# A change to a kernel

A Trainium2 kernel in raw Bass. Each change is traced through the code before it is run; then its result is given, and at the end why.

## The inputs

From the reference program:

~~~python
kernel_name = 'mk_xattn_ffn_d1_seqx_r4_3b9cda'
~~~

The reference program's inputs, by name, type and shape:

~~~text
x: float32 [8, 256, 512]
ctx_2048: float32 [8, 256, 512]
mask_Bx1x2048_fk1: float32 [8, 1, 512]
L0_xattn_Wq: float32 [256, 256]
L0_xattn_bq: float32 [256]
L0_xattn_Wk: float32 [256, 256]
L0_xattn_bk: float32 [256]
L0_xattn_Wv: float32 [256, 256]
L0_xattn_bv: float32 [256]
L0_ffn_router_w: float32 [8, 512]
L0_ffn_shared_gate: float32 [352, 512]
L0_ffn_shared_up: float32 [352, 512]
L0_ffn_shared_down: float32 [512, 352]
L0_ffn_w_gate: float32 [8, 352, 512]
L0_ffn_w_up: float32 [8, 352, 512]
L0_ffn_w_down: float32 [8, 512, 352]
~~~

## The kernel

This version passes the check below. Parts that the changes do not touch are left out, as marked.

~~~python
import concourse.bass as bass
from concourse import mybir
from contextlib import ExitStack
F32 = mybir.dt.float32
BF = mybir.dt.bfloat16
HF = mybir.dt.float16
U32 = mybir.dt.uint32
I32 = mybir.dt.int32
ALU = mybir.AluOpType
ACT = mybir.ActivationFunctionType
AX = mybir.AxisListType
B = 8
T = 512
NU = 16
NG = 32
NE = 8
NTILE = 39
NP = 20
NPRE = 3
NX = 53
QP = (0, 1, 0)
KP = (0, 0, 1)
NK = 55
IT = 1 / 8
IW = (128, 128, 96)
class Queue:
    def __init__(self):
        self.items = []
    def at(self, when, emit):
        self.items.append((when, len(self.items), emit))
    def run(self, eng):
        for _, _, emit in sorted(self.items, key=lambda x: x[:2]):
            emit(eng)
class Chain:
    def __init__(self, sem):
        self.sem, self.n = sem, 0
    def step(self, eng, ins):
        ins.then_inc(self.sem, 1)
# ... lines 39 to 45 stand in the diff
    recs = nc.dram_tensor("scr_recs", (NU, 128, 32), F32, kind="Internal").ap()
    xs = nc.dram_tensor("scr_xs", (256 * NP, T), BF, kind="Internal").ap()
    ys = nc.dram_tensor("scr_ys", (128 * NTILE, T), BF, kind="Internal").ap()
    stack = ExitStack()
    with stack:
        def sb(name, shape, dt):
            return stack.enter_context(nc.sbuf_tensor(name, shape, dt))
        def sem(name):
            return stack.enter_context(nc.semaphore(name))
        X = sb("X", [128, 16, T], F32)
        ident = sb("ident", [128, 128], F32)
        identb = sb("identb", [128, 128], BF)
        SW = sb("SW", [128, 4384], F32)
        sgw = SW[:, 0:1440].rearrange("p (k i) -> p k i", k=4)
        suw = SW[:, 1440:2848].rearrange("p (k i) -> p k i", k=4)
        sdw = SW[:, 2848:4384].rearrange("p (k i) -> p k i", k=3)
        YB0 = sb("YB0", [128, 8, T], BF)
        BIG = sb("BIG", [128, 8, 4352], BF)
        big = BIG[:, :, :].rearrange("p e n -> p (e n)")
        QK = big[:, 0:12288].bitcast(HF).rearrange("p (a b c d) -> p a b c d", a=3, b=2, c=4)
        identh = big[:, 12288:12416].bitcast(HF)
        SQ = big[:, 13312:15360].bitcast(F32).rearrange("p (a t) -> p a t", a=2)
        SQW = big[:, 15360:17408].bitcast(F32).rearrange("p (i k c) -> p i k c", i=2, k=2)
        OO = big[:, 17408:17664].bitcast(F32)
        late = big[:, 24576:34816].bitcast(F32)
        VT = late[:, 0:4096].rearrange("p (a b c d) -> p a b c d", a=2, b=4, c=16)
        FB = late[:, 4096:5120].rearrange("p (a t) -> p a t", a=2)
        E = sb("E", [128, 4, 4, T], F32)
        CT = sb("CT", [128, 2, 2, T], F32)
        XN = sb("XN", [128, 2, 2, T], F32)
        WP = sb("WP", [128, 3072], F32)
        WQ = WP[:, 0:1536].rearrange("p (a b c) -> p a b c", a=3, b=2)
        PT = WP[:, 1536:2560].bitcast(HF).rearrange("p (a b c) -> p a b c", a=2, b=2)
        ML = sb("ML", [128, 2, 4, T], F32)
        MB, U, A = ML[:, 0, 0:2, :], ML[:, 0, 2:4, :], ML[:, 1, 0:2, :]
        RB, T1 = ML[:, 1, 2, :], ML[:, 1, 3, :]
        bvB = sb("bvB", [128, 256], F32)
        bqkc = sb("bqkc", [128, 4], F32)
        smc = sb("smc", [128, 32], F32)
        TM = sb("TM", [128, B, 32], F32)
# ... lines 86 to 92 left out
        NMP = sb("NMP", [128, 2, 4, 8], HF)
        NT = sb("NT", [8, 2, T], HF)
# ... lines 95 to 109 left out
        PS = stack.enter_context(nc.psum_tensor("PS", [128, 8, T], F32))
# ... lines 111 to 114 left out
        ZP = ef[:, 1664:1760].bitcast(HF).rearrange("p (r k t) -> p r k t", r=2, k=3)
# ... lines 116 to 120 left out
        HS = WP[:, 0:2048].rearrange("p (r a n) -> p r a n", r=2, a=2)
        HS2 = ML[:, 1, :, :]
        H2 = (3, 0, 1, 2)
        at = [2944]
        def table(shape, dt=F32, rows=128):
            n = 1
            for k in shape:
                n *= k
            v = late[0:rows, at[0]:at[0] + n]
            at[0] += n
            if dt is not F32:
                v = v.bitcast(dt)
            return v if len(shape) == 1 else v.rearrange("p (a b) -> p a b", a=shape[0])
        LG = table([T], rows=8)
        LT, LE = table([4, 8]), table([4, 8])
        LM, LS = table([4]), table([4])
        EQ = table([4, 8])
        OH = [table([16, 8]), table([16, 8])]
        MM, PF, TT, S0, S1, PO = (table([16, 8]) for _ in range(6))
        CM = late[:, at[0] - 512:at[0] - 512 + 8 * NTILE].rearrange("p (a b) -> p a b", b=8)
        NI = table([8], I32)
        TC, I0, I1, BX = (table([8]) for _ in range(4))
        SF = table([16])
        EF = table([NTILE])
        tri, ones = table([128]), table([128])
        rv = rev8[:, :].rearrange("p (o a) -> p o a", o=1).broadcast_to([128, 4, 8])
        cf = CT[:, :, :, :].rearrange("p a b n -> p (a b n)").bitcast(BF)
        xf = XN[:, :, :, :].rearrange("p a b n -> p (a b n)").bitcast(BF)
        XS = [cf[:, 1024 * i:1024 * i + 1024].rearrange("p (a n) -> p a n", a=2) for i in range(2)]
        XT = [cf[:, 2048 + 1024 * i:3072 + 1024 * i].rearrange("p (k n) -> p k n", k=4) for i in range(2)]
        YS = [xf[:, 1024 * i:1024 * i + 1024].rearrange("p (a n) -> p a n", a=2) for i in range(2)]
        HT = [xf[:, 2048 + 768 * i:2816 + 768 * i].rearrange("p (k n) -> p k n", k=3) for i in range(2)]
        HE = E[:, 2, 0, 0:384].bitcast(BF).rearrange("p (a n) -> p a n", a=2)
        GB = E[:, 0, 0:4, :].rearrange("p a t -> p (a t)").bitcast(BF).rearrange("p (a t) -> p a t", a=8)
        def qb(u):
            return (u % 3 - 1) % 3
        s = {n: sem(n) for n in (
# ... lines 158 to 164 stand in the diff
        s_ct = [sem(f"ct{i}") for i in range(2)]
        s_mb = [sem(f"mb{i}") for i in range(2)]
        s_pw = [sem(f"pw{i}") for i in range(2)]
        s_ld = [sem(f"ld{i}") for i in range(3)]
# ... lines 169 to 175 stand in the diff
        pe, act, dve, pool, sp = (Queue() for _ in range(5))
        dch, pch = Chain(s["dch"]), Chain(s["pch"])
        ring, mring = [], []
        for g in range(NG):
            for st in range(4):
                for jj in range(2):
                    ring.append((g / 2 + (st + .5 * jj) * IT, ("x", g, st, jj)))
                    for a in range(2):
                        mring.append((g / 2 - 1 + (st + .1 + .5 * jj + .01 * a) * IT, ("s", g, st, jj, a)))
            ring.append((g / 2 - 1 + 5.75 * IT, ("n", g)))
        for w in range(NU):
            ring += [(w - 3 + 3.75 * IT, ("q", w, 0)), (w - 3 + 4.75 * IT, ("q", w, 1)),
                     (w - 3 + 6.75 * IT, ("k", w, 0)), (w - 3 + 7.75 * IT, ("k", w, 1))]
            mring += [(w - 2 + .75 * IT, ("v", w, 0)), (w - 2 + 2.75 * IT, ("v", w, 1))]
        mring.append((-3 + 3.6 * IT, ("w",)))
        for b in range(B):
            mring.append((2 * b - 3 + 3.7 * IT if b == 0 else 2 * b - 4 + 5.8 * IT, ("f", b)))
        ring.sort()
        mring.sort()
        zi = {name: i for i, (_, name) in enumerate(ring)}
        yi = {name: i for i, (_, name) in enumerate(mring)}
        when_at = {name: t for t, name in ring + mring}
        NRING, NMX = len(ring), len(mring)
        def slot(name):
            return 3 + 2 * (zi[name] % 2)
        def take_slot(e, name):
            if zi[name] >= 2:
                e.wait_ge(s["rc"], zi[name] - 1)
        def take_bank(e, name):
            if yi[name] >= 3:
                e.wait_ge(s["mc"], yi[name] - 2)
        def load_x(b):
            return lambda e: e.dma_start(X[:, 2 * b:2 * b + 2, :], x[b].rearrange("(o p) t -> p o t", p=128))\
                .then_inc(s_x[b], 16)
        def load_source(e, b):
            e.dma_start(CT[:, b % 2, :, :], ctx[b].rearrange("(o p) t -> p o t", p=128)).then_inc(s_ct[b % 2], 16)
        def load_mask(e, b):
            e.dma_start(MB[:, b % 2, :], mask[b:b + 1, :].broadcast_to([128, T])).then_inc(s_mb[b % 2], 16)
# ... lines 214 to 217 left out
        def sp_setup(e):
# ... lines 219 to 226 left out
            e.dma_start(bvB[:, :], bv.broadcast_to([128, 256])).then_inc(s["cst"], 16)
# ... lines 228 to 230 left out
            def f(e):
                if i == 0:
                    e.wait_ge(s["fz"], 1)
                e.dma_start(xs[256 * i:256 * i + 256].rearrange("(a p) t -> p a t", p=128), YB0[:, 0:2, :])\
                    .then_inc(s["fill"], 16)
            return f
        for i in range(NP):
            sp.at(3.27 + .5 * i, fill_slots(i))
        def load_tm(e):
            m8 = mask.rearrange("b (c t) -> b c t", t=32)
            for b in range(B):
                e.dma_start(TM[:, b, :], m8[b:b + 1].broadcast_to([8, 16, 32])).then_inc(s["tm"], 16)
        sp.at(0.3, load_tm)
        for b in range(2, B):
            sp.at(2 * b - 6 + .02, load_x(b))
# ... lines 246 to 249 left out
        sp.at(10.02, load_shared)
        sp.at(-20, sp_setup)
# ... lines 252 to 255 left out
        def pool_setup(e):
# ... lines 257 to 259 left out
            e.memset(OO, 1.0).then_inc(s["oo"], 1)
            e.memset(zero[:, :], 0.0)
            e.memset(identh, 0.0).then_inc(s["id"], 1)
            e.wait_ge(s["id"], 1)
            e.affine_select(out=identh, in_=identh, compare_op=ALU.not_equal, fill=1.0, base=0,
                            pattern=[[-1, 128]], channel_multiplier=1).then_inc(s["id"], 1)
            e.memset(ident[:, :], 0.0).then_inc(s["id"], 1)
            e.wait_ge(s["id"], 3)
            e.affine_select(out=ident[:, :], in_=ident[:, :], compare_op=ALU.not_equal, fill=1.0, base=0,
                            pattern=[[-1, 128]], channel_multiplier=1).then_inc(s["id"], 1)
            e.memset(identb[:, :], 0.0).then_inc(s["id"], 1)
            e.wait_ge(s["id"], 5)
            e.affine_select(out=identb[:, :], in_=identb[:, :], compare_op=ALU.not_equal, fill=1.0, base=0,
                            pattern=[[-1, 128]], channel_multiplier=1).then_inc(s["id"], 1)
            e.iota(iotai[:, :], [[1, NTILE]], base=0, channel_multiplier=0).then_inc(s["id"], 1)
            e.wait_ge(s["id"], 7)
            e.tensor_copy(iotaf[:, :], iotai[:, :]).then_inc(s["id"], 1)
            e.wait_ge(s["id"], 8)
            e.tensor_scalar(rev8[:, :], iotaf[:, 0:8], -1.0, 8.0, ALU.mult, ALU.add).then_inc(s["id"], 1)
            e.memset(VT[:, :, :, :, 16:32], 1.0).then_inc(s["vt1"], 1)
            e.memset(YB0[:, 0:2, :], 0.0).then_inc(s["fz"], 1)
        pool.at(-20, pool_setup)
        def aux_store(e):
            e.wait_ge(s["ax"], 1)
            def q_row(r, p, k):
                e.dma_start(auxq[:, r, :].rearrange("b (c t) -> b c t", t=32), ZP[:, p, k, :]).then_inc(s["axw"], 16)
            def k_row(r, p):
                e.dma_start(auxk[:, r, :].rearrange("b (c t) -> b c t", t=32), ZP[:, p, 2, :]).then_inc(s["axw"], 16)
            q_row(0, 0, 0)
            q_row(1, 1, 0)
            q_row(2, 0, 1)
            q_row(3, 1, 1)
            q_row(4, 0, 1)
            k_row(2, 0)
            k_row(3, 0)
            k_row(4, 1)
            e.dma_start(auxk[:, 0:2, :].rearrange("b r t -> b (r t)"), ef[0:8, 0:512].bitcast(HF))\
                .then_inc(s["axw"], 16)
# ... lines 298 to 316 stand in the diff
            e.wait_ge(s["msk"], 16)
            e.tensor_scalar(Z[:, 0, :], MK[:, :], -1.0, 32000.0, ALU.add, ALU.mult)
            e.tensor_scalar(Z[:, 1, :], MK[:, :], 32000.0, None, ALU.mult)
            dch.step(e, e.tensor_scalar(Z[:, 2, :], MK[:, :], -1.0, 32000.0, ALU.add, ALU.mult))
            dch.step(e, e.tensor_copy(ZP[:, 0, :, :], Z[:, :, :]))
            e.tensor_tensor(ZP[:, 1, :, :], Z[:, :, :], ZP[:, 0, :, :], ALU.subtract).then_inc(s["ax"], 1)
        dve.at(-10.8, dve_aux)
        def norm(n, tA, tP, tB, tN):
            k = 2 if n < 8 else 4
            x0 = 2 * n if n < 8 else 4 * (n - 8)
            def stage_a(e):
                if n < 8:
                    e.wait_ge(s_x[n], 16)
                else:
                    e.wait_ge(s["a"], 4 * (n - 7))
                if n:
                    e.wait_ge(s["lnB"], n)
                for i in range(k):
                    dch.step(e, e.bn_stats(ST6[:, i, :], X[:, x0 + i, :]))
                for i in range(k):
                    ins = e.bn_aggr(MV[:, i, :], ST6[:, i, :])
                dch.step(e, ins)
                e.tensor_scalar(VE[:, 0:k], MV[:, 0:k, 1], 1e-5, None, ALU.add).then_inc(s["lnA"], 1)
            def stage_p(e):
                e.wait_ge(s["lnA"], n + 1)
                if n:
                    e.wait_ge(s["lnB"], n)
                e.tensor_tensor(R0[:, 0:k], VE[:, 0:k], mhalf[:, 0:k], ALU.pow).then_inc(s["lnP"], 1)
            def stage_b(e):
                e.wait_ge(s["lnP"], n + 1)
                if n >= 2:
                    e.wait_ge(s["xn"], n - 1)
                r, t, rr = R0[:, 0:k], RT[:, 0:k], RR[:, n % 2, 0:k]
                dch.step(e, e.tensor_tensor(t, r, r, ALU.mult))
                dch.step(e, e.tensor_tensor(t, t, VE[:, 0:k], ALU.mult))
                dch.step(e, e.tensor_scalar(t, t, -0.5, 1.5, ALU.mult, ALU.add))
                dch.step(e, e.tensor_tensor(rr, r, t, ALU.mult))
                e.scalar_tensor_tensor(NMR[:, n % 2, 0:k], MV[:, 0:k, 0], -1.0, rr, ALU.mult, ALU.mult)\
                    .then_inc(s["lnB"], 1)
            def normalise(e):
                e.wait_ge(s["lnB"], n + 1)
                if n < 8:
                    if n >= 2:
                        e.wait_ge(s["rp"], zi["q", 2 * n - 3, 1] + 1)
                    dst = XN[:, n % 2, :, :]
                else:
# ... lines 363 to 366 left out
                    elif n == 8:
                        e.wait_ge(s["mp"], yi["v", 15, 1] + 1)
                        e.wait_ge(s["rp"], zi["k", 15, 1] + 1)
                    else:
                        e.wait_ge(s["rp"], zi["q", 15, 1] + 1)
# ... lines 372 to 381 left out
        def weight_norms():
            name = ("w",)
            bank = yi[name] % 3
            def squares(e):
# ... lines 386 to 388 left out
                e.activation(SQW[:, 1, :, :], WQ[:, 1, :, :], ACT.Square).then_inc(s["sw2"], 1)
            act.at(-15, squares)
            def mm(e):
                e.wait_ge(s["sw2"], 1)
                e.wait_ge(s["oo"], 1)
# ... lines 394 to 398 left out
                ins.then_inc(s["mp"], 1)
            pe.at(when_at[name], mm)
            def fetch(e):
                e.wait_ge(s["mp"], yi[name] + 1)
                dch.step(e, e.tensor_copy(NQK, PS[:, bank, 0:4]))
                e.tensor_tensor(BB, bqkc[:, :], bqkc[:, :], ALU.mult)
                e.tensor_scalar(NQK[:, 0:2], NQK[:, 0:2], 131072.0, None, ALU.mult).then_inc(s["mc"], 1)
            dve.at(when_at[name] + DA, fetch)
            def base_q(e):
                e.wait_ge(s["mc"], yi[name] + 1)
                pch.step(e, e.tensor_scalar(BB, BB, 512.0, None, ALU.mult))
                pch.step(e, e.tensor_tensor(IQ, NQK[:, 0:2], BB[:, 0:2], ALU.add))
# ... lines 411 to 414 left out
        def balance(b):
# ... lines 416 to 418 left out
            def squares(e):
                e.wait_ge(s_ct[b % 2], 16 * (b // 2 + 1))
                if b >= 2:
                    e.wait_ge(s["mp"], yi["f", b - 2] + 1)
# ... lines 423 to 425 left out
                ins.then_inc(s["sqa"], 1)
            act.at(-14 if b == 0 else when_at[name] - 1.2 * IT, squares)
            def mm(e):
                take_bank(e, name)
                e.wait_ge(s["sqa"], b + 1)
                for kt in range(2):
                    ins = e.matmul(PS[:, bank, 0:1], OO, SQA[:, b % 2, kt:kt + 1], start=(kt == 0), stop=(kt == 1))
                ins.then_inc(s["mp"], 1)
            pe.at(when_at[name], mm)
            def fetch(e):
                e.wait_ge(s["mp"], yi[name] + 1)
                if b:
                    e.wait_ge(s["krd"], b)
                e.tensor_tensor(KN, NQK[:, 2:4], PS[:, bank, 0:1].broadcast_to([128, 2]), ALU.mult)\
                    .then_inc(s["mc"], 1)
            dve.at(when_at[name] + DA, fetch)
            def ratio(e):
                e.wait_ge(s["mc"], yi[name] + 1)
                if b >= 2:
                    e.wait_ge(s["rc"], zi["k", 2 * b - 3, 1] + 1)
                pch.step(e, e.tensor_tensor(KN, KN, BB[:, 2:4], ALU.add))
                pch.step(e, e.tensor_scalar(KN, KN, 1e-30, None, ALU.max))
                pch.step(e, e.tensor_tensor(KN, KN, PW[:, 2:4], ALU.pow))
                e.tensor_tensor(r8, KN, IQ, ALU.mult).then_inc(s["krd"], 1)
            pool.at(when_at[name] + .31 * IT, ratio)
            def invert(e):
                e.wait_ge(s["krd"], b + 1)
                e.reciprocal(sk, r8).then_inc(s["krr"], 1)
            dve.at(when_at[name] + .6 * IT, invert)
            def columns(e):
                e.wait_ge(s["krr"], b + 1)
                e.tensor_tensor(bq, bqkc[:, 0:2], r8, ALU.mult)
                pch.step(e, e.tensor_scalar(sk, sk, 256.0, None, ALU.mult))
                e.tensor_tensor(bk, bqkc[:, 2:4], sk, ALU.mult).then_inc(s["bal"], 1)
            pool.at(when_at[name] + .32 * IT, columns)
        def project_qk(w, i):
            b, o = w // 2, w % 2
            def half(h):
                name = ("qk"[i], w, h)
                cols = slice(256 * h, 256 * h + 256)
                def mm(e):
# ... lines 467 to 474 left out
                    for kt in range(2):
                        src = XN[:, b % 2, kt, cols] if i == 0 else CT[:, b % 2, kt, cols]
                        ins = e.matmul(PS[:, slot(name), 0:256], WQ[:, i, kt, 128 * o:128 * o + 128], src,
                                       start=(kt == 0), stop=(kt == 1))
                    ins.then_inc(s["rp"], 1)
                pe.at(when_at[name], mm)
                def evac(e):
                    e.wait_ge(s["rp"], zi[name] + 1)
                    e.wait_ge(s["bal"], b + 1)
                    if w and h == 0:
                        e.wait_ge(s["fr%d" % i], w)
                    e.activation(FB[:, i, cols], PS[:, slot(name), 0:256], ACT.Identity,
                                 bias=COL[:, b % 2, 4 * i + 2 + o:4 * i + 3 + o],
                                 scale=COL[:, b % 2, 4 * i + o:4 * i + o + 1]).then_inc(s["rc"], 1)
                act.at(when_at[name] + DA, evac)
            half(0)
            half(1)
        def split_part(w, i):
            b = w // 2
            name = ("qk"[i], w, 1)
            chain = pch if w or i else dch
            t1 = T1[:, :] if w or i else ef[:, 7168:7680]
            fr, pt = s["fr%d" % i], s["pt%d" % i]
            z = zero[:, 0:1].broadcast_to([128, T])
            def split(e):
                e.wait_ge(s["rc"], zi[name] + 1)
                e.wait_ge(s_mb[b % 2], 16 * (b // 2 + 1))
                if w == 0:
                    e.wait_ge(s["id"], 1)
                if w:
                    e.wait_ge(pt, w)
                    e.wait_ge(s_pw[i], 48 * w)
                    e.wait_ge(s["pt%d" % (1 - i)], w + i)
                e.tensor_tensor(t1, FB[:, i, :], MB[:, b % 2, :], ALU.mult).then_inc(fr, 1)
                e.wait_ge(fr, w + 1)
                chain.step(e, e.tensor_tensor(PT[:, i, 0, :], t1, z, ALU.add))
                e.tensor_tensor(PT[:, i, 1, :], t1, PT[:, i, 0, :], ALU.subtract).then_inc(pt, 1)
            (pool if w or i else dve).at(when_at[name] + .4 * IT, split)
            def write(e):
                e.wait_ge(pt, w + 1)
                for m in range(3):
                    e.dma_start(prt[w, i, :, 16 * m:16 * m + 16, :], PT[:, i, (QP, KP)[i][m], :]).then_inc(s_pw[i], 16)
            sp.at(when_at[name] + 1.7 * IT, write)
        def load_unit(w):
            b = w // 2
            def emit(e):
                e.wait_ge(s_pw[0], 48 * (w + 1))
# ... lines 522 to 533 stand in the diff
            def part(j):
                name = ("v", w, j)
                st = 2 * half + j
                bank = yi[name] % 3
                def mm(e):
                    take_bank(e, name)
                    if j == 0:
                        e.wait_ge(s_ct[b % 2], 16 * (b // 2 + 1))
                        if w == 0:
                            e.wait_ge(s["w2"], 16)
                    for kt in range(2):
                        ins = e.matmul(PS[:, bank, 0:256], CT[:, b % 2, kt, 128 * st:128 * st + 128],
                                       WQ[:, 2, kt, :], start=(kt == 0), stop=(kt == 1))
                    ins.then_inc(s["mp"], 1)
                pe.at(when_at[name], mm)
                def evac(e):
                    e.wait_ge(s["mp"], yi[name] + 1)
                    if w == 0 and j == 0:
                        e.wait_ge(s["cst"], 32)
                    if b >= 2:
                        e.wait_ge(s["av"], 16 * (b - 1))
                    e.tensor_tensor(VT[:, b % 2, st, :, 0:16], PS[:, bank, 0:256].rearrange("p (h d) -> p h d", d=16),
                                    bvB[:, :].rearrange("p (h d) -> p h d", d=16), ALU.add).then_inc(s["mc"], 1)
                dve.at(when_at[name] + DA, evac)
                def scale(e):
                    e.wait_ge(s["mc"], yi[name] + 1)
                    v = VT[:, b % 2, st, :, 0:16]
                    m = smc[:, 4 * b + st:4 * b + st + 1].rearrange("p (a c) -> p a c", a=1).broadcast_to([128, 16, 16])
                    e.tensor_tensor(v, v, m, ALU.mult).then_inc(s["vs"], 1)
                pool.at(when_at[name] + .4 * IT, scale)
            part(0)
            part(1)
        def load_ctx(b):
            def emit(e):
                e.wait_ge(s["mp"], yi["v", 2 * b - 3, 1] + 1)
                e.wait_ge(s["rp"], zi["k", 2 * b - 3, 1] + 1)
                load_source(e, b)
                e.wait_ge(s["pt0"], 2 * b - 2)
                e.wait_ge(s["pt1"], 2 * b - 2)
                load_mask(e, b)
            sp.at(when_at["v", 2 * b - 3, 1] + .4 * IT, emit)
        def scores_max(g):
            u, j0 = g // 2, 2 * (g % 2)
            for tt in range(4):
                for jj in range(2):
                    for a in range(2):
                        name = ("s", g, tt, jj, a)
# ... lines 581 to 587 stand in the diff
                        def mx(e, tt=tt, jj=jj, a=a, name=name):
                            e.wait_ge(s["mp"], yi[name] + 1)
                            c = 4 * tt + 2 * a + jj
                            e.tensor_reduce(MX[:, g % 2, c:c + 1], PS[:, yi[name] % 3, :], AX.X, ALU.max)\
                                .then_inc(s["mc"], 1)
                        pe.at(when_at[name], mm)
                        dve.at(when_at[name] + DA, mx)
            last = ("s", g, 3, 1, 1)
            def split(e):
                e.wait_ge(s["mc"], yi[last] + 1)
                if g >= 2:
                    e.wait_ge(s["rp"], zi["n", g - 2] + 1)
                top = MX[:, g % 2, :].rearrange("p (t a j) -> p t a j", t=4, a=2)
                p = NMP[:, g % 2, :, :].rearrange("p t (a q j) -> p t a q j", a=2, q=2)
                dch.step(e, e.tensor_scalar(p[:, :, :, 0, :], top, -1 / 32768, None, ALU.mult))
                e.scalar_tensor_tensor(p[:, :, :, 1, :], top, -1 / 32768, p[:, :, :, 0, :], ALU.mult, ALU.subtract)\
                    .then_inc(s["nm"], 1)
            dve.at(when_at[last] + DA + .001 * IT, split)
            name = ("n", g)
            turned = PS[0:8, slot(name), :].bitcast(HF)
            def turn(e):
                take_slot(e, name)
                e.wait_ge(s["nm"], g + 1)
                if g == 0:
                    e.wait_ge(s["id"], 2)
                for tt in range(4):
                    ins = e.transpose(turned[:, 128 * tt:128 * tt + 128], NMP[:, g % 2, tt, :], identh)
                ins.then_inc(s["rp"], 1)
            pe.at(when_at[name], turn)
            def evac(e):
                e.wait_ge(s["rp"], zi[name] + 1)
                if g >= 2:
                    e.wait_ge(s_nl[g % 2], 32 * (g // 2))
                e.activation(NT[:, g % 2, :], turned[:, 0:T], ACT.Copy).then_inc(s["rc"], 1)
# ... lines 622 to 628 stand in the diff
            sp.at(when_at[name] + .3 * IT, place)
        def attend(g):
            u, j0, b = g // 2, 2 * (g % 2), g // 4
            t0 = g / 2
            for st in range(4):
                for jj in range(2):
                    name = ("x", g, st, jj)
                    def mm(e, st=st, jj=jj, name=name):
                        if st == 0 and jj == 0:
                            e.wait_ge(s_nl[g % 2], 32 * (g // 2 + 1))
                        take_slot(e, name)
                        for a in range(2):
                            rows = slice(64 * a, 64 * a + NK)
                            ins = e.matmul(PS[:, slot(name) + a, :],
                                           QK[rows, qb(u), 1, j0 + jj, 128 * st:128 * st + 128],
                                           QK[rows, qb(u), 0, j0 + jj, :], start=True, stop=True)
                        ins.then_inc(s["rp"], 1)
                    pe.at(when_at[name], mm)
                    def ex(e, st=st, jj=jj, name=name):
                        e.wait_ge(s["rp"], zi[name] + 1)
                        if 4 * g + st >= 4:
                            e.wait_ge(s["av"], 4 * g + st - 3)
                        elif st == 0 and jj == 0:
                            e.wait_ge(s["axw"], 10 * 16)
                            e.wait_ge(s["pt0"], 1)
                        e.activation(E[:, st, 2 * jj:2 * jj + 2, :], PS[:, slot(name):slot(name) + 2, :], ACT.Exp,
                                     scale=1 / 1024).then_inc(s["rc"], 1)
                    act.at(when_at[name] + DA, ex)
                def av(e, st=st):
                    e.wait_ge(s["rc"], zi["x", g, st, 1] + 1)
                    if st == 0:
                        if g:
                            e.wait_ge(s["ave"], g)
                        else:
                            e.wait_ge(s["vt1"], 1)
                        if g % 4 == 0:
                            e.wait_ge(s["vs"], 4 * (b + 1))
# ... lines 666 to 669 left out
                    ins.then_inc(s["av"], 1)
                pe.at(t0 + (st + 1.25) * IT, av)
            def evac(e):
                e.wait_ge(s["av"], 4 * g + 4)
                if g >= 2:
                    e.wait_ge(s_u[g % 2], 16 * (g // 2))
                e.activation(U[:, g % 2, :], PS[:, AVB, :], ACT.Copy).then_inc(s["ave"], 1)
            act.at(t0 + 4.6 * IT, evac)
            def move(e):
                e.wait_ge(s["ave"], g + 1)
                e.dma_start(usc[u, g % 2], U[:, g % 2, :]).then_inc(s_u[g % 2], 16)
            sp.at(t0 + 5.2 * IT, move)
        def finish_unit(u):
            b, o = u // 2, u % 2
            t0 = u + 1 + 6 / 32
            def read(e):
                e.wait_ge(s_u[0], 16 * (u + 1))
                e.wait_ge(s_u[1], 16 * (u + 1))
                if u:
                    e.wait_ge(s["rr"], u)
                src = usc[u].rearrange("g (h d) t -> (g h) d t", d=32)
                e.dma_start(SM[:, :], src[:, 16, :].rearrange("h (c t) -> h c t", t=32)).then_inc(s["sr"], 16)
                if u == 0:
                    e.wait_ge(s["ax"], 1)
                if u >= 2:
                    e.wait_ge(s["a"], u - 1)
                e.dma_start(A[:, u % 2, :], src[:, 0:16, :]).then_inc(s_ua[u % 2], 16)
            sp.at(t0 + 5 / 32, read)
            def recip(e):
                e.wait_ge(s["sr"], 16 * (u + 1))
                if u:
                    e.wait_ge(s["rw"], 16 * u)
                if u == 0:
                    e.wait_ge(s["tm"], 16 * B)
                dch.step(e, e.reciprocal(RC[:, :], SM[:, :]))
                e.tensor_tensor(RC[:, :], RC[:, :], TM[:, b, :], ALU.mult).then_inc(s["rr"], 1)
            dve.at(t0 + 14.9 / 32, recip)
# ... lines 707 to 725 stand in the diff
        norm(0, -12, -13, -11, -11)
        norm(1, -1.5, -1.45, -1.4, -1.35)
        for b in range(2, B):
            norm(b, 2 * b - 5 + .70, 2 * b - 5 + .75, 2 * b - 4 + .31, 2 * b - 4 + .40)
        for w in range(NU):
            project_qk(w, 0)
            project_qk(w, 1)
            split_part(w, 0)
            split_part(w, 1)
            project_v(w)
            load_unit(w)
        for b in range(2, B):
            load_ctx(b)
        for g in range(NG):
            scores_max(g)
            attend(g)
        for u in range(NU):
            finish_unit(u)
        seq = [("T", 0, 0), ("T", 0, 1), ("T", 1, 0), ("G", 0, 2), ("T", 1, 1), ("G", 0, 0), ("T", 2, 0), ("R", 0),
               ("G", 1, 2), ("T", 2, 1), ("T", 3, 0), ("R", 1), ("T", 3, 1), ("G", 2, 2), ("R", 2), ("G", 3, 2), ("R", 3),
               ("G", 0, 1), ("C",), ("G", 1, 0), ("G", 1, 1)]
        seq += [("D", 0, nt) for nt in range(NPRE)] + [("G", 2, 0), ("G", 2, 1), ("G", 3, 0), ("G", 3, 1)]
        last = [("D", blk, nt) for blk in range(4) for nt in range(4)][NPRE:]
        guq = [q for q in seq if q[0] in "TG"]
        gi = {q: i for i, q in enumerate(guq)}
        tq = {q: i for i, q in enumerate([q for q in guq if q[0] == "T"])}
        hq = {q: i for i, q in enumerate([q for q in guq if q[0] == "G"])}
        dq = {q: i for i, q in enumerate([q for q in seq + last if q[0] in "RDC"])}
        ndq = len(dq) - len(last)
        tuse = {blk: gi["T", blk, 1] for blk in range(4)}
        base, dt_ = 17.0, 1 / 32
        tb = base + len(seq) * dt_ + 1
        def when(item):
            if item in last:
                return tb + NP + 2.1 + last.index(item) * 2.5
            if item in (("R", 3), ("C",)):
                return base + (seq.index(item) + 1.2) * dt_
            return base + seq.index(item) * dt_
        def wait_pair(e, q):
            i = gi[q] - 2
            if i >= 0:
                p = guq[i]
                if p[0] == "T":
# ... lines 769 to 771 left out
        def bc(ap, n=4):
            return ap.rearrange("p (a o) -> p a o", o=1).broadcast_to([128, n, 8])
        def turn_block(blk, j):
            item = ("T", blk, j)
            pair = 2 * (gi[item] % 2)
            def mm(e):
                if blk == 0 and j == 0:
                    e.wait_ge(s["mc"], NMX)
                    e.wait_ge(s["rc"], NRING)
# ... lines 781 to 795 left out
        def shared_gate_up(blk, it):
# ... lines 797 to 800 left out
                def f(e):
                    if c == 0 and k == 0:
                        wait_pair(e, item)
                        e.wait_ge(s["te"], 2 * (blk + 1))
                        if blk == 0:
                            e.wait_ge(s["sw"], 48)
                    wide = w + 8 if it == 2 and c == 0 else w
                    ins = e.matmul(PS[0:wide, pair + c, :], (sgw, suw)[c][:, k, 128 * it:128 * it + wide],
                                   yT[blk][:, k, :], start=(k == 0), stop=(k == 3))
                    if c == 1 and k == 3:
                        ins.then_inc(s["gu"], 1)
# ... lines 812 to 815 left out
            def tanh(e):
# ... lines 817 to 825 left out
                else:
                    e.wait_ge(s_pw[0], 48 * NU)
                    e.wait_ge(s_pw[1], 48 * NU)
                e.activation(TH[0:w, hq[item] % 2, :], PS[0:w, pair, :], ACT.Tanh, scale=0.5).then_inc(s["th"], 1)
            act.at(when(item) + .5 * dt_, tanh)
            def hidden(e):
                e.wait_ge(s["th"], hq[item] + 1)
                if it == 2:
                    e.wait_ge(s["lg"], blk + 1)
                    if blk == 0:
                        e.wait_ge(s["pt0"], NU)
                        e.wait_ge(s["pt1"], NU)
                    else:
                        e.wait_ge(s["a"], NU - 1 if blk == 1 else NU)
                    dst = HS2[0:w, H2[blk], :]
                else:
# ... lines 842 to 844 left out
                    else:
                        e.wait_ge(s["rp"], NRING)
                        e.wait_ge(s["mp"], NMX)
                        e.wait_ge(s_pw[0], 48 * NU)
                        dst = HS[0:w, blk, it, :]
                e.scalar_tensor_tensor(dst, TH[0:w, hq[item] % 2, :], 1.0, PS[0:w, pair + 1, :],
                                       ALU.add, ALU.mult).then_inc(s["h"], 1)
            dve.at(when(item) + .7 * dt_, hidden)
        def router(blk):
# ... lines 854 to 866 left out
            def top2(e):
# ... lines 868 to 875 left out
                dch.step(e, e.tensor_reduce(LS, LE, AX.X, ALU.add))
                dch.step(e, e.reciprocal(LS, LS))
                dch.step(e, e.tensor_tensor(LE, LE, bc(LS), ALU.mult))
                for c in range(2):
# ... lines 880 to 885 left out
                    if c == 0:
                        dch.step(e, e.scalar_tensor_tensor(LE, OH[0][:, t, :], -2.0, LE, ALU.mult, ALU.add))
            tr = when(("T", 2, 1)) + .7 * dt_ if blk == 0 else when(item) + .1 * dt_
# ... lines 889 to 893 left out
        def route():
# ... lines 895 to 897 left out
            def total(e):
                e.tensor_tensor(MM, OH[0], OH[1], ALU.add).then_inc(s["M"], 1)
# ... lines 900 to 909 left out
            def slots(e):
# ... lines 911 to 916 left out
                def running(src, a, b, n):
                    d = 1
                    while d < n:
                        dst = a if src is not a else b
                        e.tensor_copy(dst[:, 0:d], src[:, 0:d])
                        st(e, e.tensor_tensor(dst[:, d:n], src[:, d:n], src[:, 0:n - d], ALU.add))
                        src = dst
                        d *= 2
                    return src
                s_ = running(TT, S0, S1, 16)
                e.tensor_scalar(NI, s_[:, 15, :], 127.0, None, ALU.add)
# ... lines 928 to 933 left out
                st(e, e.tensor_tensor(PO, PO, PF, ALU.add))
                st(e, e.tensor_tensor(PO, PO, BX.rearrange("p (o a) -> p o a", o=1).broadcast_to([128, 16, 8]),
                                      ALU.add))
                for i in range(2):
                    st(e, e.tensor_tensor(OH[i], OH[i], PO, ALU.mult))
                    st(e, e.tensor_reduce(SF, OH[i], AX.X, ALU.add))
                    st(e, e.tensor_copy(SL[:, i, :], SF))
                st(e, e.tensor_tensor(CM, bc(iotaf[:, :], NTILE),
                                      inc.rearrange("p (o a) -> p o a", o=1).broadcast_to([128, NTILE, 8]),
                                      ALU.is_ge))
                st(e, e.tensor_reduce(EF, CM, AX.X, ALU.add))
# ... lines 945 to 963 left out
        def shared_down(blk, nt):
# ... lines 965 to 984 left out
            def evac(e):
# ... lines 986 to 988 left out
                e.scalar_tensor_tensor(acc, PS[:, bank, :], 0.5, acc, ALU.mult, ALU.add).then_inc(s["de"], 1)
            dve.at(when(item) + .7 * dt_, evac)
        def add_base(blk):
            def f(e):
                e.wait_ge(s["xn"], 8 + blk + 1)
                for nt in range(4):
                    ins = e.tensor_tensor(X[:, 4 * blk + nt, :], X[:, 4 * blk + nt, :], Y[blk % 2][:, nt, :], ALU.add)
                ins.then_inc(s["ba"], 1)
            return f
        def narrow(blk):
            def f(e):
                e.wait_ge(s["xn"], 8 + blk + 1)
                if blk == 0:
                    e.wait_ge(s["fill"], 16 * NP)
                if blk == 2:
                    e.wait_ge(s["pt0"], NU)
                    e.wait_ge(s["pt1"], NU)
                if blk == 3:
                    e.wait_ge(s["ave"], NG)
                    e.wait_ge(s_u[0], 16 * NU)
                    e.wait_ge(s_u[1], 16 * NU)
                e.activation(YBF[blk], Y[blk % 2], ACT.Copy).then_inc(s["yb"], 1)
            return f
        for q in seq + last:
            if q[0] == "T":
# ... lines 1014 to 1024 left out
        norm(10, 14.80, 14.85, 15.10, when(("T", 0, 1)) + .6 * dt_)
        t0 = when(("G", 0, 0))
        norm(11, t0 + .8 * dt_, t0 + .85 * dt_, t0 + .9 * dt_, when(("G", 1, 2)) + .56 * dt_)
        act.at(when(("T", 0, 1)) + .55 * dt_, narrow(0))
        act.at(when(("T", 1, 1)) + .55 * dt_, narrow(1))
# ... lines 1030 to 1033 left out
        pool.at(t0 + .9 * dt_, add_base(2))
        pool.at(t0 + .95 * dt_, add_base(3))
        def early_expert(i):
            def f(e):
                if i <= 2:
                    e.wait_ge(s["rp"], zi["x", 31 if i else 29, 3, 1] + 1)
                if i == 3:
                    e.wait_ge(s["rc"], zi["k", 15, 1] + 1)
                if i >= 5:
                    e.wait_ge(s["av"], 4 * NG)
                load_expert(i)(e)
            return f
        for i in range(7):
            pool.at(15.3 if i == 0 else 16.95 + i / 1000 if i < 4 else t0 + (.86 + i / 1000) * dt_, early_expert(i))
        expert, regs = {}, []
        def load_slots(j):
            def f(e):
                if j == 0:
                    e.wait_ge(s["sc"], 16 * 32)
                    e.wait_ge(s["ba"], 3)
                    e.wait_ge(s["yb"], 3)
                    e.wait_ge(s["gu"], tuse[2] + 1)
                if j >= 2:
                    e.wait_ge(s["xt"], j - 1)
                e.dma_start(XS[j % 2], xs[256 * j:256 * j + 256].rearrange("(a p) t -> p a t", p=128))\
                    .then_inc(s_xs[j % 2], 16)
            sp.at(tb + j - 1.5, f)
# ... lines 1061 to 1081 left out
        def gate_up(j, a):
# ... lines 1083 to 1113 left out
            def hidden(e):
# ... lines 1115 to 1120 left out
                e.scalar_tensor_tensor(HE[:, a, 0:352], TH[:, a, 0:352], 1.0, PS[:, 2 * a + 1, 0:352],
                                       ALU.add, ALU.mult).then_inc(s["h2"], 1)
# ... lines 1123 to 1148 left out
        def down(j, a):
# ... lines 1150 to 1170 left out
            if a == 1 or r == NTILE - 1:
# ... lines 1172 to 1175 left out
                sp.at(tb + j + 1.9, store)
# ... lines 1177 to 1184 left out
        def gather(i, c):
            n = 2 * i + c
            def f(e):
                if n == 0:
                    e.wait_ge(s_ys[0], 8 * NP)
                    e.wait_ge(s_ys[1], 8 * NP)
                    e.wait_ge(s["h"], len(hq))
                if n >= 8:
                    e.wait_ge(s["ga"], n - 7)
                e.indirect_dma_start(GB[:, n % 8, :], None, ys,
                                     bass.IndirectOffsetOnAxis(ap=SL[:, c, i:i + 1], axis=0)).then_inc(s_g[n % 8], 16)
            pool.at(te + n, f)
            def add(e):
# ... lines 1198 to 1202 left out
                e.scalar_tensor_tensor(X[:, i, :], GB[:, n % 8, :], M8[:, i, c:c + 1], X[:, i, :],
                                       ALU.mult, ALU.add).then_inc(s["ga"], 1)
            dve.at((when(("D", i // 4, i % 4)) + .5 if i >= NPRE else when(last[0]) + .1 + .1 * i) + .05 * c, add)
            if c:
# ... lines 1207 to 1209 left out
                sp.at(te + n + .7, store)
# ... lines 1211 to 1213 left out
        sp.at(1000, lambda e: e.wait_ge(s["out"], 16 * 16))
        block = stack.enter_context(nc.Block())
        @block.sync
        def _(eng):
            sp.run(eng)
# ... lines 1219 to 1230 left out
def kernel(**inputs):
# ... lines 1232 to 1238 left out
    def rows(w):
        return c(w.T.reshape(-1, 128, w.shape[0]).transpose(1, 0, 2))
    def down(w):
        t = np.zeros((384, w.shape[0]), w.dtype)
        t[:352] = w.T
        return t.reshape(3, 128, w.shape[0]).transpose(1, 0, 2).reshape(128, -1)
    mask = a["mask_Bx1x2048_fk1"].reshape(8, 512)
    arrays = {
# ... lines 1247 to 1249 left out
        "maskc": c(mask.reshape(32, 128).T),
        "wqkv": c(np.stack([rows(a[p + n]) for n in ("Wq", "Wk", "Wv")], axis=1)),
        "bqk": c(np.concatenate([a[p + "bq"].reshape(2, 128).T, a[p + "bk"].reshape(2, 128).T], axis=1)),
# ... lines 1253 to 1260 left out
    args = {n: nc.dram_tensor(f"in_{n}", v.shape, mybir.dt.from_np(v.dtype), kind="ExternalInput").ap()
            for n, v in arrays.items()}
    out = nc.dram_tensor("out_0", (8, 256, 512), F32, kind="ExternalOutput").ap()
# ... lines 1264 to 1266 left out
~~~

## The check

Each version is built for the chip and then run in the instruction-level simulator with its race detector on. The run must end, and the outputs must be finite and agree with the reference within bounds. A version can fail by a data race, a semaphore race, a deadlock, NaN or inf, wrong values, a read of memory that it has not written, or a refusal by the build. The simulator fills memory that was never written with NaN and refuses most reads of bytes that still belong to an earlier tile. The race detector takes semaphore waits and drains, with what follows from them, as order. Queue order serves between TensorE's matmuls and transposes, except in the row-tile case below; on another engine it does not order a compute instruction's write after an earlier compute instruction's read, whatever the distance. It also counts as data races, when nothing orders them, two engines on one PSUM bank and 32-partition quadrant, reads included; two matmuls from different row tiles of one tiling mode into one bank and quadrant; and two Pool instructions in which different Q7 cores both read or both write the same 16 partitions, the cores being counted from each operand's start partition. A wait on an engine's compute instruction covers its earlier compute instructions. Most reads of SBUF or PSUM bytes last written under another tensor's name are refused, padding included.

## Change 1, to the kernel above

~~~diff
--- before.py
+++ after.py
@@ -39,7 +39,7 @@
         self.n += 1
         eng.wait_ge(self.sem, self.n)
 def xattn_moe(nc, x, ctx, mask, maskc, wqkv, bqk, bv, sg, su, sd, we, out):
-    prt = nc.dram_tensor("scr_parts", (NU, 2, 8, NK, T), HF, kind="Internal").ap()
+    prt = nc.dram_tensor("scr_parts", (NU, 2, 8, 48, T), HF, kind="Internal").ap()
     auxq = nc.dram_tensor("scr_auxq", (B, 5, T), HF, kind="Internal").ap()
     auxk = nc.dram_tensor("scr_auxk", (B, 7, T), HF, kind="Internal").ap()
     usc = nc.dram_tensor("scr_u", (NU, 2, 128, T), F32, kind="Internal").ap()
@@ -158,7 +158,7 @@
             "we", "fill", "fz", "tr", "M", "rt", "sc", "yb", "xt", "xte", "g2", "th2", "h2", "d2", "de2", "ga", "hp", "ht", "hte",
             "w1", "w2", "tm", "fr0", "fr1", "pt0", "pt1",
             "w", "sw", "msk", "ax", "axw", "id", "vt1", "cst", "nm", "av",
-            "rp", "rc", "mp", "mc", "oo", "sw2", "sqa", "bal0", "knd", "krd", "krr", "bal", "axp0",
+            "rp", "rc", "mp", "mc", "oo", "sw2", "sqa", "bal0", "knd", "krd", "krr", "bal",
             "ave", "vs", "sr", "rr", "rw", "rb", "a", "lnA", "lnP", "lnB", "xn",
             "dch", "pch", "gu", "te", "th", "h", "lg", "dn", "de", "ba", "y", "le", "rx", "out")}
         s_x = [sem(f"x{i}") for i in range(B)]
@@ -169,7 +169,6 @@
         s_nl = [sem(f"nl{i}") for i in range(2)]
         s_u = [sem(f"u{i}") for i in range(2)]
         s_ua = [sem(f"ua{i}") for i in range(2)]
-        s_ap = [sem(f"axp{i}") for i in "eo"]
         s_ys = [sem(f"ys{i}") for i in range(2)]
         s_xs = [sem(f"xs{i}") for i in range(2)]
         s_g = [sem(f"gth{i}") for i in range(8)]
@@ -298,19 +297,6 @@
             e.dma_start(auxk[:, 5:7, :].rearrange("b r t -> b (r t)"), ef[0:8, 512:1024].bitcast(HF))\
                 .then_inc(s["axw"], 16)
         pool.at(-12.5, aux_store)
-        def aux_place(b):
-            def f(e):
-                if b < 2:
-                    e.wait_ge(s["axw"], 10 * 16)
-                for i in range(2):
-                    n = 7 if i else 5
-                    src = (auxq, auxk)[i][b].rearrange("(o r) t -> o r t", o=1).broadcast_to([8, n, T])
-                    for o in range(2):
-                        e.dma_start(prt[2 * b + o, i, :, 48:48 + n, :], src).then_inc(s_ap[b % 2] if b else s["axp0"], 16)
-            return f
-        pool.at(-12.4, aux_place(0))
-        for b in range(1, B):
-            sp.at(-1 + .1 if b == 1 else 2 * b - 4 + .1, aux_place(b))
         def dve_aux(e):
             e.memset(ef[0:8, 0:512].bitcast(HF), 32000.0)
             e.memset(ef[0:8, 512:1024].bitcast(HF), 32768.0)
@@ -522,12 +508,17 @@
                 e.wait_ge(s_pw[1], 48 * (w + 1))
                 if w >= 3:
                     e.wait_ge(s["rp"], zi["x", 2 * w - 5, 3, 1] + 1)
-                e.wait_ge(s_ap[b % 2], 64 * ((b + 1) // 2)) if b else e.wait_ge(s["axp0"], 64)
+                if w == 0:
+                    e.wait_ge(s["axw"], 10 * 16)
+                done = s_ld[w % 3]
                 for i in range(2):
-                    src = prt[w, i].rearrange("(j a) r t -> a r j t", a=2)
-                    n = NK if i else NX
+                    src = prt[w, i].rearrange("(j a) m t -> a m j t", a=2)
+                    aux = (auxq, auxk)[i][b].rearrange("r (o t) -> r o t", o=1)
+                    n = 7 if i else 5
                     for a in range(2):
-                        e.dma_start(QK[64 * a:64 * a + n, qb(w), i, :, :], src[a, 0:n]).then_inc(s_ld[w % 3], 16)
+                        e.dma_start(QK[64 * a:64 * a + 48, qb(w), i, :, :], src[a]).then_inc(done, 16)
+                        e.dma_start(QK[64 * a + 48:64 * a + 48 + n, qb(w), i, :, :], aux.broadcast_to([n, 4, T]))\
+                            .then_inc(done, 16)
             sp.at(w - 2 + 2.9 * IT, emit)
         def project_v(w):
             b, half = w // 2, w % 2
@@ -581,7 +572,7 @@
                         def mm(e, tt=tt, jj=jj, a=a, name=name):
                             take_bank(e, name)
                             if g % 2 == 0 and tt == jj == a == 0:
-                                e.wait_ge(s_ld[u % 3], 4 * 16 * (u // 3 + 1))
+                                e.wait_ge(s_ld[u % 3], 8 * 16 * (u // 3 + 1))
                             rows = slice(64 * a, 64 * a + NX)
                             e.matmul(PS[:, yi[name] % 3, :], QK[rows, qb(u), 0, j0 + jj, 128 * tt:128 * tt + 128],
                                      QK[rows, qb(u), 1, j0 + jj, :], start=True, stop=True).then_inc(s["mp"], 1)
@@ -622,7 +613,7 @@
             act.at(when_at[name] + DA, evac)
             def place(e):
                 e.wait_ge(s["rc"], zi[name] + 1)
-                e.wait_ge(s_ld[u % 3], 4 * 16 * (u // 3 + 1))
+                e.wait_ge(s_ld[u % 3], 8 * 16 * (u // 3 + 1))
                 for a in range(2):
                     e.dma_start(QK[64 * a + NX:64 * a + NK, qb(u), 0, j0:j0 + 2, :], NT[4 * a:4 * a + 4, g % 2, :])\
                         .then_inc(s_nl[g % 2], 16)
@@ -707,19 +698,21 @@
             def spread(e):
                 e.wait_ge(s["rr"], u + 1)
                 e.dma_start(recs[u], RC[:, :]).then_inc(s["rw"], 16)
+            sp.at(t0 + 17.5 / 32, spread)
+            def gather_back(e):
                 e.wait_ge(s["rw"], 16 * (u + 1))
                 if u:
                     e.wait_ge(s["a"], u)
                 e.dma_start(RB[:, :], recs[u].rearrange("(h o c) t -> h o (c t)", o=1, c=16)
                             .broadcast_to([8, 16, T])).then_inc(s["rb"], 16)
-            sp.at(t0 + 17.5 / 32, spread)
+            sp.at(t0 + (26 if u < 14 else 18) / 32, gather_back)
             def add(e):
                 e.wait_ge(s["rb"], 16 * (u + 1))
                 e.wait_ge(s_ua[u % 2], 16 * (u // 2 + 1))
                 e.wait_ge(s["xn"], b + 1)
                 pch.step(e, e.tensor_tensor(RB[:, :], A[:, u % 2, :], RB[:, :], ALU.mult))
                 e.tensor_tensor(X[:, u, :], X[:, u, :], RB[:, :], ALU.add).then_inc(s["a"], 1)
-            pool.at(t0 + 24 / 32, add)
+            pool.at(t0 + (33 if u < 14 else 24) / 32, add)
         weight_norms()
         for b in range(B):
             balance(b)
~~~

### Trace

1. The hunks in order.
 - `prt` shrinks from NK = 55 to 48 rows per head.
 - Semaphore `axp0` and the pair `s_ap` go.
 - `aux_place` goes from the Pool (b = 0) and SP (b = 1..7) queues, with its `axw` wait.
 - `load_unit` drops the wait on `s_ap`/`axp0`, gains an `axw` wait at w == 0, and issues 8 DMAs: 48 rows from `prt`, and 5 or 7 rows straight from `auxq`/`auxk`.
 - The waits on `s_ld` in `scores_max` and `place` go from 4*16 to 8*16 per use.
 - `spread` is split, with `gather_back` as its own SP item at t0+26/32 (u < 14) or t0+18/32. `add` moves to t0+33/32 for u < 14.

2. Are all 48 rows of `prt` written, and none beyond? `write` stores `prt[w, i, :, 16 * m:16 * m + 16, :]` for m = 0, 1, 2, so rows 0..47 of 8 heads, from the 128 partitions of PT. That is exactly the new shape. `load_unit` waits `s_pw[0]` and `s_pw[1]` at 48*(w+1), which is three DMAs of 16 per unit.

3. Shapes of the new loads. `prt[w, i]` is (8, 48, 512); "(j a) m t -> a m j t" with a=2 gives (2, 48, 4, 512). `src[a]` is (48, 4, 512) and the destination `QK[64 * a:64 * a + 48, qb(w), i, :, :]` is (48, 4, 512). `auxq[b]` (5, 512) becomes (5, 1, 512), then [5, 4, 512]; `auxk[b]` becomes [7, 4, 512]. The destination starts at partition 48 or 112 with n rows. The partition comes from dim 0, and every destination element is named once. The Trainium skill's DMA page lets a source repeat as a broadcast. Both sides are fp16, so nothing is cast on the SP queue. The innermost run is 512 elements, so descriptors are few.

4. Do the rows hold what they held? Formerly q loaded rows 0..52 and k rows 0..54, with rows 48 on taken from a copy of the same `auxq`/`auxk` row for every head. Now q gets 48+5 = 53 and k gets 48+7 = 55. `scores_max` reads 53 rows of both. `attend` reads 55; q rows 53 and 54 come from `place`, which writes `QK[64 * a + NX:64 * a + NK, ...]`. No row is missing, and no two DMAs of a load overlap.

5. Is the aux data in DRAM before its first read? `aux_store` has visible DMAs: five q rows, three k rows, and two k blocks for rows 0:2 and 5:7, ten in all. SP waits `s["axw"]` at 160 inside `load_unit(0)`, at -2 + .3625 = -1.6375. That is the full sum, so every store has landed. Units 1 to 15 are issued later by the same queue that waited, and nothing writes auxq or auxk again.

6. Was the removed Pool wait on `axw` at -12.4 protecting the stores' sources in `ef`? Those are `ZP` at columns 1664..1759 and rows 0..7 of columns 0..511 and 512..1023. The visible later writer is the exp into E, and `ex` keeps its own `e.wait_ge(s["axw"], 10 * 16)` at g = 0, st = 0, jj = 0. The DVE's t1 is at ef 7168..7679, disjoint. Pool's printed work after -12.4 goes to other names; the columns of some small tables lie in lines left out, so an alias there cannot be examined. GB is far later on Pool, after rc, av and h counts that follow from those ACT instructions.

7. Semaphore arithmetic of `s_ld`. Each unit adds 2*2*2*16 = 128. Unit 0 on semaphore 0: wait 128. Unit 3: 256. Unit 15: 128*6 = 768. Both printed waits use 8*16*(u//3+1). Can load w+3 add before a wait of unit w is passed? `load_unit(3)` waits for rp of ("x", 1, 3, 1), the last score matmul of unit 0. `attend` there waited `s_nl`, which follows from `place`, itself after its `s_ld` wait on SP. `place(1)` is at .5-1+.756 = .256, and load_unit(3) at 1.3625 on the same queue. The PE wait in scores_max for g = 0 precedes x of g = 1 in PE order. So each wait is passed before the next round increments; the same rp wait covers overwriting QK slot qb(w), including the new narrow rows.

8. Now the split of `spread`. SP times: read(u) = u+1.344, spread(u) = u+1.734, gather_back(u) = u+2.0 for u < 14. For u = 14: spread 15.734, gather_back 15.75; u = 15: 16.734, 16.75. Order is always spread(u), gather_back(u), spread(u+1); gather_back(13) at 15.0 comes before spread(14). Thus `rw` >= 16*(u+1) can be met only by spreads 0..u. On DVE, `recip(u+1)` waits rw 16*(u+1) before overwriting RC, and spread(u+1) needs its rr, so no extra increment gets in.

9. RB reuse. gather_back(u) waits `s["a"]` >= u, so add(u-1) has completed its reads and writes of RB. add(u) waits `rb` 16*(u+1). The A slot: read(u) waits a >= u-1, i.e. add(u-2), which used the same parity. It is now at u+.219, earlier than u+1.344.

10. Deadlock by moved times? add(u) now stands on Pool at u+2.219 and needs gather_back(u) at u+2.0, spread at u+1.734, recip at u+1.653, and read at u+1.344. gather_back(u) also needs add(u-1) at u+1.219. For u = 14 the numbers are add(13) 15.219, gather_back(14) 15.75, add(14) 15.9375. SP items just before u+2.0: the q write of w = u+4 at u+1.806 needs Pool split at u+1.644, before add(u). place of g = 2u+4 at u+1.756 needs ACT. The k write at u+2.181 lies after gather_back and needs split at u+2.019, before add(u). load_ctx at 2b-4.606 needs the split at 2b-4.98. Every traced wait points backwards in time, so no cycle forms.

11. Consumers of `a`. norm(10) waits 12 at 14.80; add(11) is at 13.219. norm(8) and norm(9) have left-out times, but their stage_a waits lnB behind norm(7), whose stage_b is at 10.31, while add(3) and add(7) are at 5.22 and 9.22. norm(11) and `hidden` need 15 or 16; adds 14 and 15 kept their times. X[:, u] is still written after the `xn` wait and read after `a`.

12. Weighing. The riskiest new access is the read of auxq/auxk by SP, closed by `e.wait_ge(s["axw"], 10 * 16)` in `load_unit(0)`; next is the s_ld count, closed by both 8*16 waits. The remaining doubt is a left-out alias or a left-out use of `s_ld`. The forecast is a pass.

Verdict before the run: it passes the check (chance of passing: 90 in 100).

### Result

The version passed the check. It also gave the right result on a Trainium2 chip.

## Why change 1 passed

A near version deadlocked:

~~~text
DeadlockException: Deadlock detected!
simulate(): machine quiescent with 5 timeline(s) still parked — deadlock:
  Core 0: PL waits for DVE, DVE waits for PL.
  Core 0: PL is stuck at I-12484 (EventSemaphore, just before kernel.py:330): lnA (Sem155) is 11 and must be >= 12. DVE I-11187 (TensorScalarPtr, kernel.py:325) would add 1, but comes 9 instructions after I-11173, where DVE is stuck.
  Core 0: DVE is stuck at I-11173 (EventSemaphore, just before kernel.py:321): a (Sem154) is 15 and must be >= 16. PL I-12506 (TensorTensor, kernel.py:714) would add 1, but comes 15 instructions after I-12484, where PL is stuck.
[cut]
~~~

From that version to this one:

~~~diff
--- before.py
+++ after.py
@@ -706,5 +706,5 @@
                 e.dma_start(RB[:, :], recs[u].rearrange("(h o c) t -> h o (c t)", o=1, c=16)
                             .broadcast_to([8, 16, T])).then_inc(s["rb"], 16)
-            sp.at(t0 + 26 / 32, gather_back)
+            sp.at(t0 + (26 if u < 14 else 18) / 32, gather_back)
             def add(e):
                 e.wait_ge(s["rb"], 16 * (u + 1))
@@ -713,5 +713,5 @@
                 pch.step(e, e.tensor_tensor(RB[:, :], A[:, u % 2, :], RB[:, :], ALU.mult))
                 e.tensor_tensor(X[:, u, :], X[:, u, :], RB[:, :], ALU.add).then_inc(s["a"], 1)
-            pool.at(t0 + 33 / 32, add)
+            pool.at(t0 + (33 if u < 14 else 24) / 32, add)
         weight_norms()
         for b in range(B):
~~~

The delicate place is the Pool queue at the end of the loop over u. In `norm(11, ...)` the DVE's `stage_a` waits `e.wait_ge(s["a"], 4 * (n - 7))`, so `a` must reach 16, which only `add(15)` completes. Pool's `stage_p` waits for `lnA` at 12, which that same DVE stage raises. So `add(15)` must precede `stage_p` of norm 11 in Pool's emitted order.

`when(("G", 0, 0))` is 17 + 5/32 = 17.156, which puts `stage_p` at about 17.183. For u = 15, t0 is 16.1875. The near version's `pool.at(t0 + 33 / 32, add)` gives 17.219, behind `stage_p`. Its message shows exactly this: PL is stuck on `lnA` at 11, DVE is stuck on `a` at 15, and I-12506 is 15 instructions behind I-12484.

The line `pool.at(t0 + (33 if u < 14 else 24) / 32, add)` puts `add(15)` at 16.9375, ahead of `stage_p`. `gather_back(15)` is at 16.75, after `spread(15)` at 16.734, so the data for the add is requested in time. The rule comes from the code and the message: each queue is emitted by its sorted times, and the wait at its front holds what follows.

The other new access, the direct read of `auxq` and `auxk`, is ordered by `e.wait_ge(s["axw"], 10 * 16)`, and the `s_ld` waits match eight DMAs of 16.

The trace in hindsight. The forecast was right. Step 11 decided it: norm 11 needs `a` at 16 and "adds 14 and 15 kept their times". It did not set `add(15)` at 16.9375 against `stage_p` at 17.183, the comparison that the near version fails. Steps 5 and 7 close the new aux read and the 128-per-unit count. Step 6 left an alias in unprinted lines open, and step 11 left the times of norms 8 and 9 open; step 12 also left open an unprinted use of `s_ld`. The passing run showed no fault from any of them.

To carry over. When items of a time-sorted queue are moved later by a formula in the loop index, compute the last trips against every item on that queue whose wait depends, through another engine, on the moved one; here `add(15)` against norm 11's `stage_p`.
